# A change to a kernel

A Trainium2 kernel in Tile for eight cores. Each change is traced through the code before it is run; then its result is given, and at the end why.

## The reference

~~~python
import numpy as np
import jax
import jax.numpy as jnp
def _softmax(x, axis=-1):
    return jax.nn.softmax(x, axis=axis)
def _gelu(x):
    return jax.nn.gelu(x, approximate=True)
def _silu(x):
    return jax.nn.silu(x)
def _sigmoid(x):
    return jax.nn.sigmoid(x)
def _layernorm(x, axis=-1, eps=1e-05):
    m = jnp.mean(x, axis=axis, keepdims=True)
    v = jnp.var(x, axis=axis, keepdims=True)
    return (x - m) / jnp.sqrt(v + eps)
def _scatter_add(tgt, idx, src, axis=0):
    return tgt.at[idx].add(src)
def _segment_sum(src, seg, n):
    return jax.ops.segment_sum(src, seg, n)
kernel_name = 'mk_conv_preact_d1_conv_nhwc384_r2_fe2ccc'
def setup_float32(seed: int=0):
    np.random.seed(seed)
    _w = jnp.asarray
    def _rec_inputs():
        import jax
        import jax.numpy as jnp
        _gk = jax.random.key(0)
        x = -0.0001204 + 0.9999 * jax.random.normal(jax.random.fold_in(_gk, 1), (8, 56, 88, 192), jnp.float32)
        return x
    x = _rec_inputs()
    def _L0_conv_setup():
        import jax, jax.numpy as jnp
        import numpy as np
        WH, WW = (7, 11)
        NUM_HEADS = 8
        key = jax.random.key(0)
        ks = jax.random.split(key, 5)
        B, H, W, C = (8, 56, 88, 192)
        x = jax.random.normal(ks[0], (B, H, W, C), dtype=jnp.float32)
        s = 1.0 / np.sqrt(C)
        qkv_w = jax.random.normal(ks[1], (C, 3 * C), dtype=jnp.float32) * s
        qkv_b = jax.random.normal(ks[2], (3 * C,), dtype=jnp.float32) * 0.02
        proj_w = jax.random.normal(ks[3], (C, C), dtype=jnp.float32) * s
        proj_b = jax.random.normal(ks[4], (C,), dtype=jnp.float32) * 0.02
        return {'x': x, 'qkv_w': qkv_w, 'qkv_b': qkv_b, 'proj_w': proj_w, 'proj_b': proj_b}
    _L0_conv_all = _L0_conv_setup()
    _L0_conv_in = {k: v for k, v in _L0_conv_all.items() if k in ('qkv_w', 'qkv_b', 'proj_w', 'proj_b')}
    del _L0_conv_all
    return {'x': x, 'L0_conv_qkv_w': _L0_conv_in['qkv_w'], 'L0_conv_qkv_b': _L0_conv_in['qkv_b'], 'L0_conv_proj_w': _L0_conv_in['proj_w'], 'L0_conv_proj_b': _L0_conv_in['proj_b']}
def reference_float32(x, L0_conv_qkv_w, L0_conv_qkv_b, L0_conv_proj_w, L0_conv_proj_b):
    import jax
    import jax.numpy as jnp
    def _L0_conv_ref(x, qkv_w, qkv_b, proj_w, proj_b):
        import jax, jax.numpy as jnp
        import numpy as np
        WH, WW = (7, 11)
        NUM_HEADS = 8
        B, H, W, C = x.shape
        Wh, Ww = (WH, WW)
        nh = NUM_HEADS
        hd = C // nh
        pad_h = (Wh - H % Wh) % Wh
        pad_w = (Ww - W % Ww) % Ww
        xp = jnp.pad(x, ((0, 0), (0, pad_h), (0, pad_w), (0, 0)))
        Hp, Wp = (xp.shape[1], xp.shape[2])
        nH, nW = (Hp // Wh, Wp // Ww)
        xw = xp.reshape(B, nH, Wh, nW, Ww, C).transpose(0, 1, 3, 2, 4, 5)
        Bnw = B * nH * nW
        N = Wh * Ww
        xw = xw.reshape(Bnw, N, C)
        qkv = xw @ qkv_w + qkv_b
        q, k, v = jnp.split(qkv, 3, axis=-1)
        q = q.reshape(Bnw, N, nh, hd).transpose(0, 2, 1, 3)
        k = k.reshape(Bnw, N, nh, hd).transpose(0, 2, 1, 3)
        v = v.reshape(Bnw, N, nh, hd).transpose(0, 2, 1, 3)
        attn = jnp.einsum('bhnd,bhmd->bhnm', q, k) / jnp.sqrt(jnp.float32(hd)).astype(q.dtype)
        attn = jax.nn.softmax(attn, axis=-1)
        out = jnp.einsum('bhnm,bhmd->bhnd', attn, v)
        out = out.transpose(0, 2, 1, 3).reshape(Bnw, N, C)
        out = out @ proj_w + proj_b
        out = out.reshape(B, nH, nW, Wh, Ww, C).transpose(0, 1, 3, 2, 4, 5).reshape(B, Hp, Wp, C)
        if pad_h or pad_w:
            out = out[:, :H, :W, :]
        return out
    def _gn(v, G=32, eps=1e-05):
        B_, H_, W_, C_ = v.shape
        g = v.reshape(B_, H_, W_, G, C_ // G)
        m = jnp.mean(g, axis=(1, 2, 4), keepdims=True)
        s = jnp.var(g, axis=(1, 2, 4), keepdims=True)
        return ((g - m) / jnp.sqrt(s + eps)).reshape(v.shape)
    def _ln_c(v, eps=1e-06):
        m = jnp.mean(v, axis=-1, keepdims=True)
        s = jnp.var(v, axis=-1, keepdims=True)
        return (v - m) / jnp.sqrt(s + eps)
    def _ln_t(v, eps=1e-05):
        m = jnp.mean(v, axis=-1, keepdims=True)
        s = jnp.var(v, axis=-1, keepdims=True)
        return (v - m) / jnp.sqrt(s + eps)
    def _to_tokens(v):
        B_, H_, W_, C_ = v.shape
        return v.reshape(B_, H_ * W_, C_)
    def _from_tokens(t, like):
        return t.reshape(like.shape)
    x = x + _L0_conv_ref(_gn(x), L0_conv_qkv_w, L0_conv_qkv_b, L0_conv_proj_w, L0_conv_proj_b)
    return x
_drawn_inputs = setup_float32
def setup_float32(seed=0):
    import zlib
    import numpy as np
    out = dict(_drawn_inputs(seed))
    spreads = {}
    factors = {'L0_conv_qkv_b': 2.72, 'L0_conv_proj_b': 2.989}
    for name, (base, spread) in spreads.items():
        noise = np.random.default_rng([zlib.crc32(name.encode()), seed]).standard_normal(out[name].shape)
        drawn = base * np.exp(spread * noise) if base else spread * noise
        out[name] = jnp.asarray(drawn.astype(out[name].dtype))
    for name, factor in factors.items():
        out[name] = (out[name] * factor).astype(out[name].dtype)
    return out
def setup_inputs():
    return {k: jnp.asarray(v).astype(jnp.bfloat16) for k, v in setup_float32(0).items()}
def reference(**inputs):
    out = reference_float32(**{k: v.astype(jnp.float32) for k, v in inputs.items()})
    return jax.tree.map(lambda v: v.astype(jnp.bfloat16), out)
~~~

## The kernel

This version passes the check below.

~~~python
import contextlib
import math
import concourse.bass as bass
import concourse.tile as tile
from concourse import mybir
from concourse.libnrt import (
    PhysicalAddress,
    get_dma_mask_from_physical,
    logical_to_physical_core_id,
)
F32 = mybir.dt.float32
BF = mybir.dt.bfloat16
I16 = mybir.dt.int16
ALU = mybir.AluOpType
ACTF = mybir.ActivationFunctionType
ENG = mybir.EngineType
H, W, C = 56, 88, 192
T = H * W
NU = 20
UP = [128] * 16 + [108, 128, 128, 52]
OFF = [2 * sum(UP[:u]) for u in range(NU)]
NH, HD = 8, 24
WT = 77
SCALE = 1.0 / math.sqrt(HD)
EPS = 1e-5
RANGE = 60
GROUPS = [(w0, min(3, 64 - w0)) for w0 in range(0, 64, 3)]
KC = 96
UNITS_DONE = [2, 4, 7, 9, 12, 14, 17, 20]
def input_shard_spec():
    return {}
LOADS = [(0, 2), (2, 6), (6, 10), (10, 14), (14, 16), (16, 17), (17, 19), (19, 20)]
def load_image(nc, xn, xi):
    for u0, u1 in LOADS:
        p = UP[u0]
        nc.sync.dma_start(
            out=xn[0:p, u0:u1, :],
            in_=xi[OFF[u0] : OFF[u0] + 2 * p * (u1 - u0), :].rearrange(
                "(u p j) c -> p u (j c)", p=p, j=2),
        )
def kernel(tc, ins, outs):
    nc = tc.nc
    x = ins["x"]
    xf = x[:, :, :, :].flatten().rearrange("(i t c) -> i t c", c=C, t=T)
    qkv_w, qkv_b = ins["L0_conv_qkv_w"], ins["L0_conv_qkv_b"]
    proj_w, proj_b = ins["L0_conv_proj_w"], ins["L0_conv_proj_b"]
    outf = outs[0][:, :, :, :].flatten().rearrange("(i t c) -> i t c", c=C, t=T)
    with tc.sbuf_pool(name="const", bufs=1) as cp:
        xn = cp.tile([128, NU, 2 * C], BF, name="xn")
        recv = cp.tile([128, 7, NU, 2 * C], BF, name="recv")
        xT = cp.tile([128, 2, T], BF, name="xT")
        outT = xT
        nc.scalar.preload_act_table_set("natural_log_exp_and_others")
        flags = cp.tile([128, 8, 2], I16, name="flags")
        mm = cp.tile([128, 2], I16, name="mm")
        rmax = cp.tile([128, 2, 3 * WT], I16, name="rmax")
        rmin = cp.tile([128, 2, 3 * WT], I16, name="rmin")
        shift = cp.tile([128, 1], F32, name="shift")
        nc.gpsimd.memset(shift[:], -64 * math.log(2.0))
        nc.gpsimd.memset(flags[:], 127 << 7)
        nc.gpsimd.memset(rmax[:], 127 << 7)
        nc.gpsimd.memset(rmin[:], 127 << 7)
        for arm in tc.SwitchCoreId([ENG.SP], n=128):
            load_image(nc, xn, xf[arm.logical % 8])
        wt = cp.tile([KC, 2, 3 * C], BF, name="wt")
        nc.sync.dma_start(out=wt[:], in_=qkv_w[:, :].rearrange("(k p) n -> p k n", p=KC))
        ones = cp.tile([128, 128], BF, name="ones")
        ident = cp.tile([128, 128], BF, name="ident")
        mg = cp.tile([128, 2, 16, 6], F32, name="mg")
        nc.vector.memset(ones[:], 1.0)
        nc.vector.memset(mg[:], 1.0 / (6 * T))
        nc.gpsimd.affine_select(
            out=ident[:], in_=ones[:], pattern=[[1, 128]], compare_op=ALU.is_equal,
            fill=0.0, base=0, channel_multiplier=-1,
        )
        for k in range(2):
            nc.gpsimd.affine_select(
                out=mg[:, k], in_=mg[:, k], pattern=[[-6, 16], [0, 6]], compare_op=ALU.is_ge,
                fill=0.0, base=-32 * k, channel_multiplier=1,
            )
            nc.gpsimd.affine_select(
                out=mg[:, k], in_=mg[:, k], pattern=[[6, 16], [0, 6]], compare_op=ALU.is_ge,
                fill=0.0, base=5 + 32 * k, channel_multiplier=-1,
            )
        xw = cp.tile([128, 2, 64 * WT], BF, name="xw")
        nc.scalar.copy(
            out=xw[KC:128, 1, :], in_=ones[KC:128, 0:1].to_broadcast([128 - KC, 64 * WT]))
        two_ones = 1 + 16256 / 2**23
        nc.vector.memset(xw[KC:128, 0, :].bitcast(F32), two_ones)
        wqk = cp.tile([128, 2, 16, 32], BF, name="wqk")
        wv = cp.tile([128, 2, C], BF, name="wv")
        nc.vector.memset(wqk[:], 0.0)
        nc.vector.memset(wv[:], 0.0)
        NV = 3
        vts = []
        for i in range(NV):
            v = cp.tile([WT, 3, NH, 32], BF, name=f"v{i}")
            nc.gpsimd.memset(v[:], 0.0)
            nc.gpsimd.memset(v[:, :, :, HD : HD + 1], 1.0)
            vts.append(v)
        st = cp.tile([128, 2, 2], F32, name="st")
        brow = cp.tile([128, 8, 32], BF, name="brow")
        brv = cp.tile([128, C], BF, name="brv")
        nc.vector.memset(brow[:], 0.0)
        wpp = cp.tile([128, 2, C], BF, name="wpp")
        nc.vector.memset(wpp[:], 0.0)
        qb = qkv_b[:].rearrange("(o n) -> o n", o=1)
        nc.gpsimd.dma_start(
            out=brow[KC : KC + 1, :, 0:HD], in_=qb[:, 0:C].rearrange("o (h d) -> o h d", d=HD)
        )
        nc.gpsimd.dma_start(out=brv[KC : KC + 1, :], in_=qb[:, 2 * C :])
        for h in range(NH):
            nc.sync.dma_start(
                out=wpp[32 * (h % 4) : 32 * (h % 4) + HD, h // 4, :],
                in_=proj_w[HD * h : HD * h + HD, :],
            )
        nc.sync.dma_start(
            out=wpp[HD : HD + 1, 0, :], in_=proj_b[:].rearrange("(o n) -> o n", o=1)
        )
        junk = cp.tile([128, 2, KC], F32, name="junk")
        musq = cp.tile([KC, 2], F32, name="musq")
        var = cp.tile([KC, 2], F32, name="var")
        lnv = cp.tile([KC, 2], F32, name="lnv")
        rstd = cp.tile([KC, 2], F32, name="rstd")
        muh = cp.tile([KC, 2, 2], BF, name="muh")
        def moments(bank, extra_bank):
            g = [bank()[:, 0:KC], bank()[:, 0:KC]]
            sm = [bank()[:, 0:1], extra_bank()[:, 0:1]]
            two = xT[:, 0, 0 : 16 * C].rearrange("p (u c) -> p u c", c=C)
            four = xT[:, 1, 0 : 8 * C].rearrange("p (i c) -> p i c", c=C)
            def sums(rows, **fl):
                for k in range(2):
                    nc.tensor.matmul(
                        sm[k], lhsT=rows[:, 64 * k : 64 * k + 128], rhs=ones[0 : rows.shape[0], 0:1],
                        **fl)
            pending = []
            for u0, u1 in LOADS:
                p = UP[u0]
                for u in range(u0, u1):
                    for j in range(2):
                        for k in range(2):
                            xs = xn[0:p, u, j * C + 64 * k : j * C + 64 * k + 128]
                            nc.tensor.matmul(
                                g[k], lhsT=xs, rhs=xs[:, 32 * k : 32 * k + KC],
                                start=u == 0 and j == 0, stop=u == NU - 1 and j == 1)
                for i in pending:
                    sums(four[:, i], start=i == 0, stop=False)
                pending = []
                if p == 128 and u1 <= 16:
                    nc.vector.tensor_tensor(
                        out=two[:, u0:u1], in0=xn[:, u0:u1, 0:C], in1=xn[:, u0:u1, C:], op=ALU.add)
                    nc.vector.tensor_tensor(
                        out=four[:, u0 // 2 : u1 // 2], in0=two[:, u0:u1:2],
                        in1=two[:, u0 + 1 : u1 : 2], op=ALU.add)
                    pending = range(u0 // 2, u1 // 2)
                else:
                    for u in range(u0, u1):
                        for j in range(2):
                            sums(xn[0:p, u, j * C : j * C + C], start=False,
                                 stop=u == NU - 1 and j == 1)
            return g, sm
        def normalize_weights(bank, g, sm, between=lambda step: None):
            between("moments")
            pe = bank()[0:KC, 0:4].rearrange("p (k t) -> p k t", t=2)
            for k in range(2):
                nc.scalar.copy(out=st[:, k, 0:1], in_=sm[k])
            for k in range(2):
                nc.vector.scalar_tensor_tensor(
                    out=junk[:, k], in0=g[k], scalar=1.0,
                    in1=ident[:, 32 * k : 32 * k + KC], op0=ALU.mult, op1=ALU.mult,
                    accum_out=st[:, k, 1:2])
                nc.tensor.matmul(
                    pe[:, k, :], lhsT=mg[:, k].rearrange("p g c -> p (g c)"), rhs=st[:, k, :],
                    start=True, stop=True)
            between("sums")
            mu = pe[:, :, 0]
            nc.scalar.activation(out=musq[:], in_=mu, func=ACTF.Square)
            between("groups")
            nc.vector.tensor_tensor(out=var[:], in0=pe[:, :, 1], in1=musq[:], op=ALU.subtract)
            nc.vector.tensor_scalar(
                out=var[:], in0=var[:], scalar1=0.0, scalar2=EPS, op0=ALU.max, op1=ALU.add)
            nc.scalar.activation(out=lnv[:], in_=var[:], func=ACTF.Ln)
            nc.scalar.activation(out=rstd[:], in_=lnv[:], func=ACTF.Exp, scale=-0.5)
            nc.vector.tensor_scalar(
                out=muh[:, :, 0], in0=mu, scalar1=-1.0, scalar2=None, op0=ALU.mult)
            nc.vector.scalar_tensor_tensor(
                out=muh[:, :, 1], in0=mu, scalar=-1.0, in1=muh[:, :, 0],
                op0=ALU.mult, op1=ALU.subtract)
            between("std")
            def hd(ap):
                return ap.rearrange("p (h d) -> p h d", d=HD)
            nc.vector.tensor_scalar(
                out=wqk[0:KC, 0, :, 0:HD], in0=hd(wt[:, 0, 0 : 2 * C]),
                scalar1=rstd[:, 0:1], scalar2=None, op0=ALU.mult)
            nc.vector.tensor_scalar(
                out=wqk[0:KC, 1, :, 0:HD], in0=hd(wt[:, 1, 0 : 2 * C]),
                scalar1=rstd[:, 1:2], scalar2=None, op0=ALU.mult)
            for k in range(2):
                nc.vector.tensor_scalar(
                    out=wv[0:KC, k, :], in0=wt[:, k, 2 * C :],
                    scalar1=rstd[:, k : k + 1], scalar2=None, op0=ALU.mult)
            between("weights")
            for wsc, nb, bsrc, k0 in ((wqk, 256, brow[:].rearrange("o h d -> o (h d)"), 0),
                                      (wv, C, brv[:], 1)):
                row = bank()
                w2d = [
                    (wsc[:, k].rearrange("p h d -> p (h d)") if k0 == 0 else wsc[:, k])[:, 0:nb]
                    for k in range(2)
                ]
                orow = row[KC : KC + 1, 0:nb]
                for k in range(2):
                    for hl in range(2):
                        nc.tensor.matmul(
                            orow, lhsT=muh[:, k, hl : hl + 1], rhs=w2d[k][0:KC],
                            start=k == 0 and hl == 0, stop=k == 1 and hl == 1)
                nc.vector.tensor_tensor(
                    out=w2d[1][KC : KC + 1], in0=orow, in1=bsrc[KC : KC + 1], op=ALU.add)
                if k0 == 0:
                    between("q bias")
        with (
            tc.psum_pool(name="psN", bufs=1) as psN,
            tc.psum_pool(name="psM", bufs=3) as psM,
            tc.sbuf_pool(name="work", bufs=2) as wk,
            contextlib.ExitStack() as sps,
        ):
            def bank():
                return psM.tile([128, 512], F32, name="item")
            warm = bank()
            for _ in range(26):
                nc.tensor.matmul(warm[:, 0:128], lhsT=ones[:], rhs=ones[:], start=True, stop=True)
            xTv = xT[:].rearrange("c k (b r w q) -> c k b w r q", b=8, r=7, w=8)
            xwv = xw[:].rearrange("c k (b w r q) -> c k b w r q", b=8, r=7, w=8)
            pts = {}
            copied = [0, 0]
            def trans(pair, h0, h1, tile_):
                pt = tile_[0:KC, 0 : 512 * (h1 - h0)].rearrange(
                    "c (h j t) -> c h j t", h=h1 - h0, j=2)
                pts[pair, h0] = pt
                for half in range(h0, h1):
                    o = 0
                    for u in (2 * pair, 2 * pair + 1):
                        n = UP[u]
                        for j in range(2):
                            xs = xn[0:n, u, j * C + KC * half : j * C + KC * half + KC]
                            nc.tensor.transpose(
                                pt[:, half - h0, j, o : o + n], xs, ident[0:n, 0:n])
                        o += n
            def evac(pair, h0, h1, *cpys):
                end = OFF[2 * pair + 1] + 2 * UP[2 * pair + 1]
                n = (end - OFF[2 * pair]) // 2
                pt = pts.pop((pair, h0))
                for half in range(h0, h1):
                    cpys[half - h0](
                        out=xT[0:KC, half, OFF[2 * pair] : end].rearrange("c (t j) -> c j t", j=2),
                        in_=pt[:, half - h0, :, 0:n])
                    window_order(half, end)
            def window_order(half, end):
                while copied[half] < 8 and 616 * (copied[half] + 1) <= end:
                    b = copied[half]
                    for w0, w1 in ((0, 3), (3, 8)) if b == 0 else ((0, 8),):
                        nc.gpsimd.tensor_copy(
                            out=xwv[0:KC, half, b, w0:w1], in_=xTv[0:KC, half, b, w0:w1])
                    copied[half] += 1
            oTw = outT[:].rearrange("c k (b r w q) -> c k b w r q", b=8, r=7, w=8)
            groups = GROUPS
            NG = len(groups)
            events = []
            qks, Ps, dens, nums, lnds, pssd, todo = {}, {}, {}, {}, {}, {}, []
            def stage_qk(g, ts=(0, 1), cpy=nc.vector.tensor_copy):
                w0, nw = groups[g]
                n = nw * WT
                if g not in qks:
                    qks[g] = wk.tile([128, 2, 2, 3 * WT], BF, name="qk")
                qk = qks[g]
                tok = slice(w0 * WT, (w0 + nw) * WT)
                for t in ts:
                    pi = psM.tile([128, 2, 256], F32, name="item")
                    for a in range(2):
                        for k in range(2):
                            h0 = 8 * t + 4 * a
                            nc.tensor.matmul(
                                pi[:, a, 0:n],
                                lhsT=wqk[:, k, h0 : h0 + 4, :].rearrange("p h d -> p (h d)"),
                                rhs=xw[:, k, tok], start=k == 0, stop=k == 1)
                    cpy(out=qk[:, t, :, 0:n], in_=pi[:, :, 0:n])
            def stage_v(g, i0, ni, cpy=nc.scalar.copy):
                w0, nw = groups[g]
                ni = min(ni, nw - i0)
                if ni <= 0:
                    return None
                vt = vts[g % NV]
                pi = psM.tile([128, 2, 256], F32, name="item")
                for i in range(ni):
                    w = w0 + i0 + i
                    for k in range(2):
                        nc.tensor.matmul(
                            pi[0:WT, i, 0:C], lhsT=xw[:, k, w * WT : (w + 1) * WT],
                            rhs=wv[:, k, :], start=k == 0, stop=k == 1)
                dst = vt[:, i0 : i0 + ni, :, 0:HD]
                src = pi[0:WT, 0:ni, 0:C].rearrange("p i (h d) -> p i h d", d=HD)
                if i0 == 0:
                    nc.vector.tensor_copy(out=dst, in_=src)
                    return None
                return lambda: cpy(out=dst, in_=src)
            def stage_s(g):
                w0, nw = groups[g]
                qk = qks.pop(g)
                pss = pssd[g] = [psS.tile([128, 2, 512], F32, name="S") for _ in range(2)]
                for a in range(2):
                    for w in range(nw):
                        ws = slice(w * WT, w * WT + WT)
                        o = (a * nw + w) * WT
                        for j in range(4):
                            rs = slice(32 * j, 32 * j + HD)
                            nc.tensor.matmul(
                                pss[j // 2][0:WT, j % 2, o : o + WT],
                                lhsT=qk[rs, 1, a, ws], rhs=qk[rs, 0, a, ws],
                                start=True, stop=True)
            def stage_exp(g):
                n2 = 2 * groups[g][1] * WT
                P = Ps[g] = wk.tile([WT, 4, 6 * WT], BF, name="P")
                pss = pssd.pop(g)
                for jj in range(2):
                    nc.scalar.activation(
                        out=P[:, 2 * jj : 2 * jj + 2, 0:n2], in_=pss[jj][0:WT, :, 0:n2],
                        func=ACTF.Exp, scale=SCALE)
            def stage_den(g):
                n2 = 2 * groups[g][1] * WT
                if g < NG - 1:
                    dens[g] = psM.tile([128, 512], F32, name="item")
                else:
                    last = psS.tile([128, 2, 512], F32, name="S")
                    nums[g], dens[g] = last[:, 0], last[:, 1]
                for j in range(4):
                    nc.tensor.matmul(
                        dens[g][32 * j : 32 * j + 32, 0:n2], lhsT=ones[0:WT, 0:32],
                        rhs=Ps[g][:, j, 0:n2], start=True, stop=True)
            def stage_num(g):
                w0, nw = groups[g]
                P = Ps.pop(g)
                vt = vts[g % NV]
                if g not in nums:
                    nums[g] = psN.tile([128, 512], F32, name="num")
                for a in range(2):
                    for w in range(nw):
                        o = (a * nw + w) * WT
                        for j in range(4):
                            nc.tensor.matmul(
                                nums[g][32 * j : 32 * j + 32, o : o + WT],
                                lhsT=vt[:, w, 4 * a + j, :], rhs=P[:, j, o : o + WT],
                                start=True, stop=True)
            def stage_ln(g):
                n2 = 2 * groups[g][1] * WT
                lnds[g] = wk.tile([128, 2 * 3 * WT], F32, name="lnd")
                nc.scalar.activation(
                    out=lnds[g][:, 0:n2], in_=dens.pop(g)[:, 0:n2], func=ACTF.Ln,
                    scale=2.0**-64)
            def stage_rexp(g):
                w0, nw = groups[g]
                nc.scalar.activation(
                    out=xw[:, :, w0 * WT : (w0 + nw) * WT],
                    in_=lnds.pop(g)[:, 0 : 2 * nw * WT].rearrange("p (a n) -> p a n", a=2),
                    func=ACTF.Exp, scale=-1.0, bias=shift[:])
            def stage_mult(g):
                w0, nw = groups[g]
                num, rcp = nums.pop(g), xw[:, :, w0 * WT : (w0 + nw) * WT]
                n = nw * WT
                for b in range(w0 // 8, (w0 + nw - 1) // 8 + 1):
                    i0, i1 = max(w0, 8 * b) - w0, min(w0 + nw, 8 * b + 8) - w0
                    cols = slice(i0 * WT, i1 * WT)
                    for a in range(2):
                        nc.vector.tensor_tensor(
                            out=oTw[:, a, b, w0 + i0 - 8 * b : w0 + i1 - 8 * b],
                            in0=num[:, a * n : a * n + n][:, cols].rearrange(
                                "p (w r q) -> p w r q", r=7, q=11),
                            in1=rcp[:, a, cols].rearrange("p (w r q) -> p w r q", r=7, q=11),
                            op=ALU.mult)
                    if w0 + i1 == 8 * b + 8:
                        todo.extend(range(0 if b == 0 else UNITS_DONE[b - 1], UNITS_DONE[b]))
            def stage_proj(when):
                u = todo.pop(0)
                events.append((when, "unit", u))
                m = UP[u]
                pi = psM.tile([128, 2, 256], F32, name="item")
                for j in range(2):
                    for a in range(2):
                        nc.tensor.matmul(
                            pi[0:m, j, 0:C],
                            lhsT=outT[:, a, OFF[u] + j : OFF[u] + j + 2 * m - 1 : 2],
                            rhs=wpp[:, a, :], start=a == 0, stop=a == 1)
                xv = xn[0:m, u, :].rearrange("p (j c) -> p j c", j=2)
                nc.vector.tensor_tensor(out=xv, in0=pi[0:m, :, 0:C], in1=xv, op=ALU.add)
            dve, act = nc.vector.tensor_copy, nc.scalar.copy
            with tc.manual_schedule(engines={ENG.PE, ENG.Activation, ENG.DVE}):
                with tc.psum_pool(name="psT", bufs=4) as psT:
                    def tr(pair, half):
                        trans(pair, half, half + 1, psT.tile([128, 512], BF, name="pt"))
                    def ev(pair, half, cpy):
                        evac(pair, half, half + 1, cpy)
                    def between(step):
                        if step == "moments":
                            tr(0, 0)
                            tr(0, 1)
                        elif step == "sums":
                            ev(0, 0, act)
                            ev(0, 1, dve)
                        elif step == "groups":
                            tr(1, 0)
                            ev(1, 0, act)
                            tr(1, 1)
                            tr(2, 0)
                            tr(2, 1)
                        elif step == "std":
                            ev(1, 1, act)
                            tr(3, 0)
                            tr(3, 1)
                            ev(2, 0, act)
                            ev(2, 1, act)
                            ev(3, 0, act)
                        elif step == "weights":
                            ev(3, 1, dve)
                        elif step == "q bias":
                            stage_qk(0, (1,), act)
                            stage_qk(0, (0,), dve)
                    g, sm = moments(bank, lambda: psN.tile([128, 512], F32, name="num"))
                    normalize_weights(bank, g, sm, between)
                psS = sps.enter_context(tc.psum_pool(name="psS", bufs=2))
                stage_s(0)
                stage_v(0, 0, 2)
                stage_v(0, 2, 1, dve)()
                left = list(range(4, NU // 2))
                def keep_warm(n):
                    junk_bank = bank()
                    for _ in range(n):
                        nc.tensor.matmul(
                            junk_bank[:], lhsT=ones[:], rhs=xn[:, 0:2, 0:256], start=True, stop=True)
                SWITCH = 5
                for g in range(SWITCH):
                    stage_exp(g)
                    if g >= 2:
                        stage_mult(g - 2)
                    stage_qk(g + 1)
                    pairs = [left.pop(0) for _ in range(2 if g == 0 else 1)]
                    for pair, cpy in zip(pairs, (act if g == 0 else dve, dve)):
                        trans(pair, 0, 2, psM.tile([128, 1024], BF, name="item"))
                        evac(pair, 0, 2, cpy, cpy)
                    if g >= 1:
                        stage_den(g - 1)
                        stage_num(g - 1)
                        stage_ln(g - 1)
                        stage_rexp(g - 1)
                    stage_v(g + 1, 0, 2)
                    late = stage_v(g + 1, 2, 1)
                    if g == SWITCH - 1:
                        stage_den(g)
                    stage_s(g + 1)
                    late()
                AHEAD = NG - 3
                for g in range(SWITCH, NG + 1):
                    stage_ln(g - 1)
                    if g == AHEAD:
                        stage_rexp(g - 1)
                    if g < NG:
                        stage_exp(g)
                    ready = min(len(todo), 1)
                    if g != AHEAD + 1:
                        stage_mult(g - 2)
                    if g == AHEAD + 1:
                        stage_qk(g + 1)
                    for _ in range(ready):
                        stage_proj(g + 0.4)
                    if g + 1 < NG and g != AHEAD + 1:
                        stage_qk(g + 1)
                    if g == AHEAD:
                        stage_num(g - 1)
                        stage_mult(g - 1)
                    else:
                        stage_rexp(g - 1)
                    if todo and not ready and 15 <= g < NG:
                        stage_proj(g + 0.5)
                    late = None
                    if g + 1 < NG:
                        stage_v(g + 1, 0, 2)
                        late = stage_v(g + 1, 2, 1)
                    if todo and g >= AHEAD:
                        stage_proj(g + 0.6)
                    if g == NG - 1:
                        keep_warm(2)
                    if g < NG and g != AHEAD:
                        stage_num(g - 1)
                    if g < NG:
                        stage_den(g)
                    if g == NG - 1:
                        stage_num(g)
                    if g + 1 < NG:
                        stage_s(g + 1)
                    if late:
                        late()
                keep_warm(4)
                stage_mult(NG - 1)
                while todo:
                    stage_proj(NG + 0.9)
        def check_range(g):
            w0, nw = GROUPS[g]
            r = xw[:, :, w0 * WT : (w0 + nw) * WT].bitcast(I16)
            for acc, op in ((rmax, ALU.max), (rmin, ALU.min)):
                av = acc[:, :, 0 : nw * WT]
                nc.gpsimd.tensor_tensor(out=av, in0=av, in1=r, op=op)
        SHARED = 9
        halved = {UNITS_DONE[5]: NU, UNITS_DONE[6]: NU + 1}
        def pieces(u):
            if u < SHARED:
                return [(0, UP[u], u // 3)]
            sem = u - SHARED + SHARED // 3
            if u in halved:
                return [(0, 64, sem), (64, UP[u], halved[u] - SHARED + SHARED // 3)]
            return [(0, UP[u], sem)]
        LAST_SEM = NU + 2 - SHARED + SHARED // 3
        def reduce_range():
            for k, (acc, op) in enumerate(((rmax, ALU.max), (rmin, ALU.min))):
                nc.vector.tensor_reduce(
                    out=mm[:, k : k + 1], in_=acc[:], axis=mybir.AxisListType.XY, op=op)
        events += [(g + 1.85, "range", g) for g in range(len(GROUPS))]
        events.sort()
        with tc.collective(
            replica_groups=[list(range(8))], shared_outs=[recv[:], flags[:]], sems=LAST_SEM + 1
        ) as cc:
            for arm in tc.SwitchCoreId([ENG.Pool, ENG.SP, ENG.DVE], n=128):
                rank = arm.logical % 8
                phys = [logical_to_physical_core_id(arm.logical - rank + r) for r in range(8)]
                mask = [get_dma_mask_from_physical(p, phys[0]) for p in phys]
                pa = PhysicalAddress.from_phys(phys[0], node_id=arm.node_id_4)
                to0 = dict(pid=pa.pnc, routing_id=pa.rid, dma_engine_mask=mask[rank])
                arrivals = sum(bin(m).count("1") for m in mask[1:])
                if rank == 0:
                    cc.wait_entry_barrier(synchronizes=[recv[:], flags[:]])
                with tc.manual_schedule(engines={ENG.SP, ENG.Pool}):
                    for _, kind, i in events:
                        if kind == "range":
                            check_range(i)
                        elif rank:
                            for p0, p1, sem in pieces(i):
                                cc.remote_dma(
                                    recv[p0:p1, rank - 1, i, :], xn[p0:p1, i, :],
                                    remote_sem=cc.sems[sem], **to0)
                    reduce_range()
                    if rank:
                        cc.remote_dma(flags[:, rank - 1, :], mm[:], remote_sem=cc.sems[LAST_SEM], **to0)
                        continue
                    nc.gpsimd.tensor_copy(out=flags[:, 7, :], in_=mm[:])
                    cc.wait_inc(cc.sems[LAST_SEM], arrivals, acquire=[flags[:]])
                    def store(u, own):
                        m = UP[u]
                        ov = outf[:, OFF[u] : OFF[u] + 2 * m, :].rearrange(
                            "i (p j) c -> p i (j c)", j=2)
                        if own:
                            nc.sync.dma_start(out=ov[:, 0], in_=xn[0:m, u, :])
                            return
                        for p0, p1, sem in pieces(u):
                            if u >= SHARED:
                                cc.wait_inc(cc.sems[sem], arrivals, acquire=[recv[p0:p1, :, u, :]])
                            elif u % 3 == 0:
                                cc.wait_inc(
                                    cc.sems[sem], 3 * arrivals, acquire=[recv[:, :, u : u + 3, :]])
                            nc.sync.dma_start(out=ov[p0:p1, 1:8], in_=recv[p0:p1, :, u, :])
                    late = UNITS_DONE[5]
                    last = UNITS_DONE[6]
                    for u in range(late):
                        store(u, True)
                        store(u, False)
                    store(late, True)
                    store(late + 1, True)
                    store(late, False)
                    for u in range(late + 2, last):
                        store(u, True)
                    for u in range(late + 1, last):
                        store(u, False)
                    for u in range(last, NU):
                        store(u, True)
                    for u in range(last, NU):
                        store(u, False)
        ok = cp.tile([128, 8, 2], BF, name="ok")
        cnt = cp.tile([1, 1], mybir.dt.int32, name="cnt")
        with tc.psum_pool(name="psF", bufs=1) as psF:
            nc.vector.tensor_scalar(
                out=ok[:, :, 0], in0=flags[:, :, 0], scalar1=float((127 + RANGE) << 7), scalar2=None,
                op0=ALU.is_le)
            nc.vector.tensor_scalar(
                out=ok[:, :, 1], in0=flags[:, :, 1], scalar1=float((127 - RANGE) << 7), scalar2=None,
                op0=ALU.is_ge)
            pf = psF.tile([1, 16], F32, name="pf")
            nc.tensor.matmul(
                pf[:], lhsT=ones[:, 0:1], rhs=ok[:].rearrange("p r k -> p (r k)"),
                start=True, stop=True)
            tot = cp.tile([1, 1], F32, name="tot")
            nc.vector.tensor_reduce(
                out=tot[:], in_=pf[:], axis=mybir.AxisListType.X, op=ALU.add)
            nc.vector.tensor_copy(out=cnt[:], in_=tot[:])
        n_ok = nc.values_load(cnt[0:1, 0:1], min_val=0, max_val=128 * 16)
        with tc.If(n_ok < 128 * 16):
            with (
                tc.psum_pool(name="slowS", bufs=1) as slS,
                tc.psum_pool(name="slowM", bufs=4) as slM,
                tc.sbuf_pool(name="slow", bufs=1) as sl,
            ):
                slow_path(
                    tc, sl, slS, slM, ins, outs[0],
                    dict(xn=xn, wqk=wqk, wv=wv, ident=ident, ones=ones, xf=xf), normalize_weights)
def slow_path(tc, sl, slS, slM, ins, out, t, normalize_weights):
    nc = tc.nc
    x, proj_w, proj_b = ins["x"], ins["L0_conv_proj_w"], ins["L0_conv_proj_b"]
    wqk, wv, ident, ones, xn = t["wqk"], t["wv"], t["ident"], t["ones"], t["xn"]
    ds = bass.ds
    wpn = sl.tile([128, 2, C], BF, name="wpn")
    xwin = sl.tile([WT, C], BF, name="xwin")
    xt = sl.tile([128, 2, WT], BF, name="xt")
    qk = sl.tile([128, 2, 2, WT], BF, name="sqk")
    v = sl.tile([WT, NH, HD], BF, name="sv")
    mx = sl.tile([WT, 4], F32, name="mx")
    sf = sl.tile([WT, 4, WT], F32, name="sf")
    p = sl.tile([WT, 4, WT], BF, name="sp")
    den = sl.tile([WT, 4], F32, name="sden")
    rc = sl.tile([WT, 4], F32, name="src")
    pT = sl.tile([WT, 4, WT], BF, name="spT")
    o = sl.tile([WT, NH, HD], BF, name="so")
    oT = sl.tile([128, 2, WT], BF, name="soT")
    y = sl.tile([WT, C], BF, name="sy")
    mom = sl.tile([128, 2, KC + 1], F32, name="mom")
    nc.vector.memset(xn[:, 16:NU, :], 0.0)
    nc.vector.memset(wpn[:], 0.0)
    nc.vector.memset(xt[:], 1.0)
    nc.vector.memset(oT[:], 1.0)
    nc.sync.dma_start(out=wpn[0:KC], in_=proj_w[:, :].rearrange("(k p) n -> p k n", p=KC))
    nc.sync.dma_start(
        out=wpn[KC : KC + 1, 1, :], in_=proj_b[:].rearrange("(o n) -> o n", o=1))
    def bank(dt=F32):
        return slM.tile([128, 2048 // mybir.dt.size(dt)], dt, name="m")
    def window(im, b, w):
        for r in range(7):
            nc.sync.dma_start(
                out=xwin[11 * r : 11 * r + 11, :],
                in_=x[ds(im, 1), ds(b + r, 1), ds(w, 11), :].rearrange("i r q c -> (i r q) c"))
        pt = bank(BF)[0:KC, 0 : 2 * 128].rearrange("p (k n) -> p k n", k=2)
        for k in range(2):
            nc.tensor.transpose(
                pt[:, k, 0:WT], xwin[:, KC * k : KC * k + KC], ident[0:WT, 0:WT])
        nc.vector.tensor_copy(out=xt[0:KC], in_=pt[:, :, 0:WT])
        for i in range(2):
            pq = bank()[:, 0:256].rearrange("p (a n) -> p a n", a=2)
            for a in range(2):
                for k in range(2):
                    h0 = 8 * i + 4 * a
                    nc.tensor.matmul(
                        pq[:, a, 0:WT],
                        lhsT=wqk[:, k, h0 : h0 + 4, :].rearrange("p h d -> p (h d)"),
                        rhs=xt[:, k, :], start=k == 0, stop=k == 1)
            nc.vector.tensor_copy(out=qk[:, i], in_=pq[:, :, 0:WT])
        pv = bank()[0:WT, 0:C]
        for k in range(2):
            nc.tensor.matmul(pv, lhsT=xt[:, k, :], rhs=wv[:, k, :], start=k == 0, stop=k == 1)
        nc.vector.tensor_copy(out=v[:], in_=pv.rearrange("p (h d) -> p h d", d=HD))
        for a in range(2):
            s = slS.tile([WT, 4, 512], F32, name="ss")
            for j in range(4):
                rs = slice(32 * j, 32 * j + 32)
                nc.tensor.matmul(
                    s[:, j, 0:WT], lhsT=qk[rs, 0, a, :], rhs=qk[rs, 1, a, :],
                    start=True, stop=True)
            nc.vector.tensor_reduce(
                out=mx[:], in_=s[:, :, 0:WT], axis=mybir.AxisListType.X, op=ALU.max)
            for j in range(4):
                nc.vector.tensor_scalar(
                    out=sf[:, j, :], in0=s[:, j, 0:WT], scalar1=mx[:, j : j + 1], scalar2=None,
                    op0=ALU.subtract)
            nc.scalar.activation(out=p[:], in_=sf[:], func=ACTF.Exp, scale=SCALE)
            nc.vector.tensor_reduce(
                out=den[:], in_=p[:], axis=mybir.AxisListType.X, op=ALU.add)
            nc.vector.reciprocal(out=rc[:], in_=den[:])
            pp = bank(BF)[0:WT, 0:512].rearrange("p (j n) -> p j n", j=4)
            for j in range(4):
                nc.tensor.transpose(pp[:, j, 0:WT], p[:, j, :], ident[0:WT, 0:WT])
            nc.vector.tensor_copy(out=pT[:], in_=pp[:, :, 0:WT])
            po = bank()[0:WT, 0:128].rearrange("p (j d) -> p j d", j=4)
            for j in range(4):
                nc.tensor.matmul(
                    po[:, j, 0:HD], lhsT=pT[:, j, :], rhs=v[:, 4 * a + j, :],
                    start=True, stop=True)
            for j in range(4):
                nc.vector.tensor_scalar(
                    out=o[:, 4 * a + j, :], in0=po[:, j, 0:HD], scalar1=rc[:, j : j + 1],
                    scalar2=None, op0=ALU.mult)
        pt = bank(BF)[0:KC, 0 : 2 * 128].rearrange("p (k n) -> p k n", k=2)
        of = o[:].rearrange("p h d -> p (h d)")
        for k in range(2):
            nc.tensor.transpose(
                pt[:, k, 0:WT], of[:, KC * k : KC * k + KC], ident[0:WT, 0:WT])
        nc.vector.tensor_copy(out=oT[0:KC], in_=pt[:, :, 0:WT])
        py = bank()[0:WT, 0:C]
        for k in range(2):
            nc.tensor.matmul(py, lhsT=oT[:, k, :], rhs=wpn[:, k, :], start=k == 0, stop=k == 1)
        nc.vector.tensor_tensor(out=y[:], in0=py, in1=xwin[:], op=ALU.add)
        for r in range(7):
            nc.sync.dma_start(
                out=out[ds(im, 1), ds(b + r, 1), ds(w, 11), :].rearrange("i r q c -> (i r q) c"),
                in_=y[11 * r : 11 * r + 11, :])
    with tc.For_i(0, 8, 1) as im:
        load_image(nc, xn, t["xf"][ds(im, 1)].rearrange("i t c -> (i t) c"))
        nc.vector.memset(mom[:], 0.0)
        with tc.For_i(0, NU, 1) as u:
            xu = xn[:, ds(u, 1), :].rearrange("p u c -> p (u c)")
            pm = bank()[:, 0 : 2 * (KC + 1)].rearrange("p (k n) -> p k n", k=2)
            for k in range(2):
                for j in range(2):
                    xs = xu[:, j * C + 64 * k : j * C + 64 * k + 128]
                    nc.tensor.matmul(
                        pm[:, k, 0:KC], lhsT=xs, rhs=xs[:, 32 * k : 32 * k + KC],
                        start=j == 0, stop=j == 1)
                for j in range(2):
                    nc.tensor.matmul(
                        pm[:, k, KC:], lhsT=xu[:, j * C + 64 * k : j * C + 64 * k + 128],
                        rhs=ones[:, 0:1], start=j == 0, stop=j == 1)
            nc.vector.tensor_tensor(out=mom[:], in0=pm, in1=mom[:], op=ALU.add)
        normalize_weights(
            bank, [mom[:, k, 0:KC] for k in range(2)], [mom[:, k, KC:] for k in range(2)])
        with tc.For_i(0, H, 7) as b:
            with tc.For_i(0, W, 11) as w:
                window(im, b, w)
~~~

## The check

Each version is built for the chip and then run in the instruction-level simulator with its race detector on. The run must end, and the outputs must be finite and agree with the reference within bounds. A version can fail by a data race, a semaphore race, a deadlock, NaN or inf, wrong values, a read of memory that it has not written, or a refusal by the build. The simulator fills memory that was never written with NaN and refuses most reads of bytes that still belong to an earlier tile. Tile gives a tile its slot at its first write; tiles of one tag take their slots in the order in which the code first writes them, while other ready work may be reordered; a deadlock over slots is found when the kernel is built. The race detector takes semaphore waits and drains, with what follows from them, as order. Queue order serves between TensorE's matmuls and transposes, except in the row-tile case below; on another engine it does not order a compute instruction's write after an earlier compute instruction's read, whatever the distance. It also counts as data races, when nothing orders them, two engines on one PSUM bank and 32-partition quadrant, reads included; two matmuls from different row tiles of one tiling mode into one bank and quadrant; and two Pool instructions in which different Q7 cores both read or both write the same 16 partitions, the cores being counted from each operand's start partition. A wait on an engine's compute instruction covers its earlier compute instructions. Most reads of SBUF or PSUM bytes last written under another tensor's name are refused, padding included.

## Change 1, to the kernel above

~~~diff
--- before.py
+++ after.py
@@ -23,7 +23,8 @@
 WT = 77
 SCALE = 1.0 / math.sqrt(HD)
 EPS = 1e-5
-RANGE = 60
+SHIFT = 64
+RANGE = 40
 GROUPS = [(w0, min(3, 64 - w0)) for w0 in range(0, 64, 3)]
 KC = 96
 UNITS_DONE = [2, 4, 7, 9, 12, 14, 17, 20]
@@ -55,11 +56,11 @@
         mm = cp.tile([128, 2], I16, name="mm")
         rmax = cp.tile([128, 2, 3 * WT], I16, name="rmax")
         rmin = cp.tile([128, 2, 3 * WT], I16, name="rmin")
-        shift = cp.tile([128, 1], F32, name="shift")
-        nc.gpsimd.memset(shift[:], -64 * math.log(2.0))
-        nc.gpsimd.memset(flags[:], 127 << 7)
-        nc.gpsimd.memset(rmax[:], 127 << 7)
-        nc.gpsimd.memset(rmin[:], 127 << 7)
+        small = cp.tile([128, 32], BF, name="small")
+        nc.gpsimd.memset(small[:], 2.0**-SHIFT)
+        nc.gpsimd.memset(flags[:], (127 + SHIFT) << 7)
+        nc.gpsimd.memset(rmax[:], (127 + SHIFT) << 7)
+        nc.gpsimd.memset(rmin[:], (127 + SHIFT) << 7)
         for arm in tc.SwitchCoreId([ENG.SP], n=128):
             load_image(nc, xn, xf[arm.logical % 8])
         wt = cp.tile([KC, 2, 3 * C], BF, name="wt")
@@ -96,7 +97,7 @@
         for i in range(NV):
             v = cp.tile([WT, 3, NH, 32], BF, name=f"v{i}")
             nc.gpsimd.memset(v[:], 0.0)
-            nc.gpsimd.memset(v[:, :, :, HD : HD + 1], 1.0)
+            nc.gpsimd.memset(v[:, :, :, HD : HD + 1], 2.0**-SHIFT)
             vts.append(v)
         st = cp.tile([128, 2, 2], F32, name="st")
         brow = cp.tile([128, 8, 32], BF, name="brow")
@@ -198,7 +199,7 @@
             for k in range(2):
                 nc.vector.tensor_scalar(
                     out=wv[0:KC, k, :], in0=wt[:, k, 2 * C :],
-                    scalar1=rstd[:, k : k + 1], scalar2=None, op0=ALU.mult)
+                    scalar1=rstd[:, k : k + 1], scalar2=2.0**-SHIFT, op0=ALU.mult, op1=ALU.mult)
             between("weights")
             for wsc, nb, bsrc, k0 in ((wqk, 256, brow[:].rearrange("o h d -> o (h d)"), 0),
                                       (wv, C, brv[:], 1)):
@@ -213,8 +214,9 @@
                         nc.tensor.matmul(
                             orow, lhsT=muh[:, k, hl : hl + 1], rhs=w2d[k][0:KC],
                             start=k == 0 and hl == 0, stop=k == 1 and hl == 1)
-                nc.vector.tensor_tensor(
-                    out=w2d[1][KC : KC + 1], in0=orow, in1=bsrc[KC : KC + 1], op=ALU.add)
+                nc.vector.scalar_tensor_tensor(
+                    out=w2d[1][KC : KC + 1], in0=bsrc[KC : KC + 1],
+                    scalar=1.0 if k0 == 0 else 2.0**-SHIFT, in1=orow, op0=ALU.mult, op1=ALU.add)
                 if k0 == 0:
                     between("q bias")
         with (
@@ -333,7 +335,7 @@
                     nums[g], dens[g] = last[:, 0], last[:, 1]
                 for j in range(4):
                     nc.tensor.matmul(
-                        dens[g][32 * j : 32 * j + 32, 0:n2], lhsT=ones[0:WT, 0:32],
+                        dens[g][32 * j : 32 * j + 32, 0:n2], lhsT=small[0:WT, :],
                         rhs=Ps[g][:, j, 0:n2], start=True, stop=True)
             def stage_num(g):
                 w0, nw = groups[g]
@@ -353,14 +355,13 @@
                 n2 = 2 * groups[g][1] * WT
                 lnds[g] = wk.tile([128, 2 * 3 * WT], F32, name="lnd")
                 nc.scalar.activation(
-                    out=lnds[g][:, 0:n2], in_=dens.pop(g)[:, 0:n2], func=ACTF.Ln,
-                    scale=2.0**-64)
+                    out=lnds[g][:, 0:n2], in_=dens.pop(g)[:, 0:n2], func=ACTF.Ln)
             def stage_rexp(g):
                 w0, nw = groups[g]
                 nc.scalar.activation(
                     out=xw[:, :, w0 * WT : (w0 + nw) * WT],
                     in_=lnds.pop(g)[:, 0 : 2 * nw * WT].rearrange("p (a n) -> p a n", a=2),
-                    func=ACTF.Exp, scale=-1.0, bias=shift[:])
+                    func=ACTF.Exp, scale=-1.0)
             def stage_mult(g):
                 w0, nw = groups[g]
                 num, rcp = nums.pop(g), xw[:, :, w0 * WT : (w0 + nw) * WT]
@@ -583,10 +584,10 @@
         cnt = cp.tile([1, 1], mybir.dt.int32, name="cnt")
         with tc.psum_pool(name="psF", bufs=1) as psF:
             nc.vector.tensor_scalar(
-                out=ok[:, :, 0], in0=flags[:, :, 0], scalar1=float((127 + RANGE) << 7), scalar2=None,
+                out=ok[:, :, 0], in0=flags[:, :, 0], scalar1=float((127 + SHIFT + RANGE) << 7), scalar2=None,
                 op0=ALU.is_le)
             nc.vector.tensor_scalar(
-                out=ok[:, :, 1], in0=flags[:, :, 1], scalar1=float((127 - RANGE) << 7), scalar2=None,
+                out=ok[:, :, 1], in0=flags[:, :, 1], scalar1=float((127 + SHIFT - RANGE) << 7), scalar2=None,
                 op0=ALU.is_ge)
             pf = psF.tile([1, 16], F32, name="pf")
             nc.tensor.matmul(
@@ -658,7 +659,9 @@
         pv = bank()[0:WT, 0:C]
         for k in range(2):
             nc.tensor.matmul(pv, lhsT=xt[:, k, :], rhs=wv[:, k, :], start=k == 0, stop=k == 1)
-        nc.vector.tensor_copy(out=v[:], in_=pv.rearrange("p (h d) -> p h d", d=HD))
+        nc.vector.tensor_scalar(
+            out=v[:], in0=pv.rearrange("p (h d) -> p h d", d=HD), scalar1=2.0**SHIFT, scalar2=None,
+            op0=ALU.mult)
         for a in range(2):
             s = slS.tile([WT, 4, 512], F32, name="ss")
             for j in range(4):
~~~

### Trace

**1. Hunks in order.**
- Constants: `SHIFT = 64` is new; `RANGE` goes from 60 to 40.
- `shift` [128,1] F32 goes. `small` [128,32] BF comes, filled with 2^-64 on Pool. `flags`, `rmax` and `rmin` start from `191 << 7`.
- Column `HD` of each `v{i}` becomes 2^-64.
- `wv` scaling gains a second multiply by 2^-64.
- The bias-row add becomes `scalar_tensor_tensor`, on one PSUM bank from tag "item", partition 96.
- `dens` matmuls take `small[0:WT, :]` as stationary operand.
- `stage_ln` loses its scale; `stage_rexp` loses its bias.
- The two `ok` thresholds move by `SHIFT`.
- The slow path's `v` copy becomes a multiply by 2^64.

No semaphore or PSUM allocation changes.

**2. New and removed names.** Is any reader of `shift` left? Its only reader was `bias=shift[:]` in `stage_rexp`, which the diff rewrites. `small` is written in full by `nc.gpsimd.memset(small[:], 2.0**-SHIFT)` at the head of the kernel, before every matmul that reads it. Tile tracks that read after write from Pool to PE, since it generates the semaphores. 2^-64 is an exact bf16 value with exponent field 63. The read `small[0:WT, :]` is [77,32], the same shape as the old `ones[0:WT, 0:32]`, so 32 output partitions per matmul still hold and all four quadrants of `dens` get written.

**3. Space.** `small` adds 64 bytes per partition and `shift` gave back 4, before padding. The large items are `recv` 107520, `xn` 15360, `xT` and `xw` 19712 each, and `work` 2 x (1848 + 3696 + 1848) = 14784. With the remaining constants the sum is about 192.4 KB of roughly 213 KB usable. Growth is small against that slack.

**4. The int16 start values.** Does 191 << 7 fit? It is 24448, under 32767. As bf16 bits it is 2^64, the centre of the new window, so the untouched columns of `rmax` and `rmin` (the last group has 1 window, 77 of 231 columns) stay neutral. `flags` rows are all overwritten or hold the same neutral value.

**5. Weight scaling.** `scalar1=rstd[:, k : k + 1], scalar2=2.0**-SHIFT`: is a pointer scalar beside an immediate legal? The Trainium skill's scalar-operand page restricts only two pointer scalars, which must share a dtype, and describes an immediate as fp32 beside another scalar of any dtype. The result is about 2^-68 for a weight near 1/14, far above bf16's smallest normal number, 2^-126. The shape is [96,192] as before.

**6. Bias row.** First pass, `k0 == 0`: `wqk` is unscaled, scalar is 1.0, so brow x 1.0 + orow equals the old sum. Second pass, `k0 == 1`: `orow` = sum of `muh` x `wv`, already carrying 2^-64, plus `brv` x 2^-64. Both terms carry the factor once. Operands are `bsrc[KC : KC + 1]` in SBUF and `orow` in PSUM, both at partition 96; a single PSUM tensor input stays within the limit of one for VectorE. The output is bf16 in SBUF. Widths are 256 and 192 on all three operands. The read of `orow` and the write into `w2d[1]` are tracked as before, by tile.

**7. Does the factor cancel in the attention?** `stage_v` gives v x 2^-64 into columns 0:24, and column 24 holds 2^-64. Columns 25:32 are zero. `stage_num` yields 2^-64 x sum(P v), with 2^-64 x sum(P) at column 24. `dens` = 2^-64 x sum(P). `stage_ln` takes ln(dens) with no scale; previously it computed ln(2^-64 x den), so the Ln input has the same value as before. `stage_rexp` forms exp(-ln) = 2^64/den, where the removed bias had taken the 2^64 out. `stage_mult` gives sum(P v)/den, and 1 at column 24, so `proj_b` in `wpp` row `HD` is still added once. First group (3 windows), a middle one, and the last, whose `nums`/`dens` share one "S" tile, all use the same code.

**8. Magnitudes.** Scores are near unit spread, so den is about 77 x 1.6 = 125, near 2^7. Then dens is near 2^-57, Ln gives about -39.5, Exp of 39.5 is near 2^57: finite in bf16 and fp32. An fp32 ulp at 39.5 is about 4e-6, giving a similar relative error after Exp, far below bf16's 2^-9. `num` entries near 2^-60 are normal in fp32. No overflow or subnormal arises for these inputs.

**9. Range check.** Could the tighter window send this run into the slow path? rcp exponent field is about 191 - 7 = 184. The thresholds are 231 << 7 = 29568 and 151 << 7 = 19328; 184 << 7 = 23552 lies inside. All 128 x 16 entries count, so `n_ok` is 2048 and the branch is skipped. A NaN or inf (bits from 32640) would still exceed 29568, so detection survives. Values up to 32767 are exact in fp32.

**10. Slow path, if entered.** `normalize_weights` scales `wv` there too; `scalar1=2.0**SHIFT` undoes it from PSUM into `v` [77,8,24], matching the rearranged source. Its denominator comes from `p` directly and carries no factor. 2^64 is a finite fp32 immediate.

**11. Ordering.** `dens` and `num` matmuls keep their banks and row tiles: K is 77 from partition 0 in both. The dropped bias operand removes one dependency on a Pool memset that nothing else relied on. The added Pool memset of `small` neighbours memsets of other tiles, with no overlap of bytes.

**12. Weighing.** No fault remains. The riskiest new access is the PE read of `small`, closed by its full-tile memset. The riskiest arithmetic is the pairing of the 2^-64 factors, closed by `dens`, `wv`, the bias row and column `HD` each carrying it exactly once. The forecast is that the version runs to the end with matching outputs.

Verdict before the run: it passes the check (chance of passing: 93 in 100).

### Result

The version passed the check.

## Why change 1 passed

A near version gave wrong values:

~~~text
AssertionError: relative error 1.082830e+18 > 2e-2
assert 1.0828298097627094e+18 < 0.02
~~~

From that version to this one:

~~~diff
--- before.py
+++ after.py
@@ -98,5 +98,5 @@
             v = cp.tile([WT, 3, NH, 32], BF, name=f"v{i}")
             nc.gpsimd.memset(v[:], 0.0)
-            nc.gpsimd.memset(v[:, :, :, HD : HD + 1], 1.0)
+            nc.gpsimd.memset(v[:, :, :, HD : HD + 1], 2.0**-SHIFT)
             vts.append(v)
         st = cp.tile([128, 2, 2], F32, name="st")
~~~

The whole change rests on every factor in the quotient carrying 2^-64 once. The easiest to miss is the constant column of `v{i}`, because it feeds the output bias rather than the attention value. `stage_den` uses `small`, so `dens` is 2^-64 times the sum of P and `stage_rexp` now yields 2^64/den. `stage_num` multiplies column `HD` of `vt` by the same P. With `nc.gpsimd.memset(v[:, :, :, HD : HD + 1], 2.0**-SHIFT)` the row becomes 2^-64 · den, `stage_mult` gives 1, and `wpp[HD : HD + 1, 0, :]` adds `proj_b` once.

The near version kept `1.0` there. Its row becomes 2^64 = 1.845e19 and `proj_b` is added that many times. `proj_b` has spread 0.02 × 2.989 = 0.0598, so the error is about 1.10e18, close to the message's 1.0828e18 over an output of about unit size. The other heads' constant rows meet zero rows of `wpp`. The range check reads only the reciprocals in `xw`, which this column does not enter, so it would not divert that version to `slow_path`.

The rule, one matched factor in numerator, constant column and denominator, comes from the code.

On a chip. No chip run of this version is shown, and a pass in the simulator leaves that open.

The trace in hindsight. The forecast was right. Step 7 decided it: it names column 24 holding 2^-64 and `stage_mult` giving 1 there, which is what the near version loses.

Step 4 is false in part: "the untouched columns of `rmax` and `rmin` (the last group has 1 window, 77 of 231 columns) stay neutral". GROUPS has 21 groups of three windows and one of one, so the 21 update all 231 columns and none is left untouched. The seed is harmless because 191 << 7 = 24448 lies between 19328 and 29568.

The result settles the doubts on the fast path: the immediate beside the pointer scalar, the bias row and the magnitudes. By step 9's numbers `slow_path` is skipped, so step 10 rests on the code alone (not run).

To carry over. When a scale factor is folded into a numerator and its denominator, list every constant that passes through the same quotient, such as a ones column that carries a bias, and check that each carries the factor exactly once.
